# Graph attention layer over 100,000 edges with sorted per-node sums

A Trainium2 kernel in raw Bass, and a series of changes to it. Each change is traced through the code, then its result is given.

The edges form 784 tiles of 128, in 98 groups of eight; SP streams their rows into 14 slots of `feed`, the vector engine and the PE score them, the scalar engine takes the exponential and scales the rows, and Pool scatters them into `ordered` in node order. The PE, the vector engine and the scalar engine walk the Python list `PLAN`, which mixes counting and ranking of five chunks with the feeding of groups. The `pairs` entries then read sorted rows into `back`, the PE sums them with one-hot matmuls in PSUM, and the vector engine adds the sums into `acc`. A last loop handles the 49 node windows seven at a time, one PSUM bank per window. All order between engines comes from counted semaphores; `pool_set`, for example, counts 25 setup instructions of Pool.

## The kernel

This version passes the check below. Parts that the changes do not touch are left out, as marked.

~~~python
from contextlib import ExitStack
import numpy as np
import concourse.bass as bass
from concourse import mybir
ALU = mybir.AluOpType
ACT = mybir.ActivationFunctionType
F32 = mybir.dt.float32
BF16 = mybir.dt.bfloat16
I16 = mybir.dt.int16
I32 = mybir.dt.int32
U32 = mybir.dt.uint32
AX_X = mybir.AxisListType.X
ENGINE = mybir.EngineType
P = 128
NODES, EDGES, FEAT = 6250, 100000, 128
EPS = 1e-5
SLOPE = 0.2
TINY = 1e-12
WINDOWS = -(-NODES // P)
BUCKETS = WINDOWS + 1
LAST_ROWS = NODES - (WINDOWS - 1) * P
COLS = EDGES // P
TAIL = EDGES - COLS * P
GT = 8
RG = 7
RT = GT * RG
ROUNDS = -(-(COLS + 1) // RT)
TILES = ROUNDS * RT
GROUPS = ROUNDS * RG
LAST_FULL = COLS - (GROUPS - 1) * GT
CHUNKS = [2, 4, 4, 2, 2]
assert sum(CHUNKS) == ROUNDS and RT >= BUCKETS - 1
FIRST = [sum(CHUNKS[:c]) for c in range(len(CHUNKS))]
STEP_ROUND = [FIRST[c] + c for c in range(len(CHUNKS))]
STEP_ROUNDS = ROUNDS + len(CHUNKS)
STEPS = STEP_ROUNDS * RG
MAXT = max(CHUNKS) * RT
SLOTS = 2 * RG
ROW = FEAT + 4
PROB, SRC = FEAT, FEAT + 1
SPAN = 9
ACT_PAIRS = 4
BB = 10
ADD_LAG = 2
PER_BANK = 3
NO_CHECK = "the table's entries are clamped on chip"
FETCH = 5
AHEAD = 4
BLOCKS = -(-TILES // P)
PLAN = [
    ("count", 0), ("stats",), ("rank", 0), ("nodes",), ("feed", 0, 1), ("feed", 1, 1), ("feed", 2, 12),
    ("count", 1), ("rank", 1), ("feed", 14, 12), ("count", 2), ("feed", 26, 4), ("rank", 2),
    ("feed", 30, 5), ("count", 3), ("rank", 3), ("feed", 35, 7), ("count", 4), ("rank", 4), ("feed", 42, 5),
    ("pairs", 0, 0, 3, 47, 4), ("pairs", 1, 0, 5, 59, 3), ("pairs", 2, 0, 5, 74, 4),
    ("pairs", 3, 0, 1, 94, 3), ("pairs", 3, 1, 2, 97, 1), ("pairs", 3, 2, 3, 98, 0), ("pairs", 4, 0, 3, 98, 0),
]
def stretches(c, r0, r1):
    cuts = {r0, r1} | {r for r in (CHUNKS[c] - 1, CHUNKS[c]) if r0 < r < r1}
    if c == 0 and r0 == 0:
        cuts.add(1)
    cuts = sorted(cuts)
    return list(zip(cuts, cuts[1:]))
def run_feeds(engine, g0, n, feed_group):
    if n == 1:
        feed_group(g0)
    else:
        with engine.Fori(g0, g0 + n) as g:
            feed_group(g)
def run_pairs(engine, c, r0, r1, g0, per, step, feed_group):
    after = {(j + 1) * RG // per - 1: j for j in range(per)}
    for lo, hi in stretches(c, r0, r1):
        def body(r):
            for k in range(RG):
                step(c, r, k)
                if k in after:
                    feed_group(g0 - per * r0 + per * r + after[k])
        if hi - lo == 1:
            body(lo)
        else:
            with engine.Fori(lo, hi) as r:
                body(r)
def early(c):
    return 0 < c < len(CHUNKS) - 1
def hot_buffer(k):
    return 2 if k == RG - 1 else k % 2
def gnn_kernel(nc, x, src, edge_attr, a, a_2, out):
    ctx = ExitStack()
    with ctx:
        def sb(name, shape, dt):
            return ctx.enter_context(nc.sbuf_tensor(name, shape, dt))
        def sem(name):
            return ctx.enter_context(nc.semaphore(name))
        ordered = nc.dram_tensor("ordered_rows", [TILES * P, ROW], F32, kind="Internal").ap()
        self_part = nc.dram_tensor("self_part", [P, WINDOWS * ROW], F32, kind="Internal").ap()
        places = nc.dram_tensor("places", [TILES, P], BF16, kind="Internal").ap()
# ... lines 96 to 157 left out
        psum = ctx.enter_context(nc.psum_tensor("psum", [P, 8 * 512], F32))
        psum_sets = psum[:, 0:6 * 512].rearrange("p (s b f) -> p s b f", s=2, b=3)
        SCORES, RANKS = 6, 7
        def bank(b, lo, n, rows=P):
            return psum[0:rows, b * 512 + lo:b * 512 + lo + n]
# ... lines 163 to 180 left out
        feed_g = feed[:, :].rearrange("p (g r) -> p g r", r=GT * ROW)
        back_g = back[:, :].rearrange("p (g r) -> p g r", r=GT * ROW)
        edge_cols = edge_attr[0:COLS * P, :].rearrange("(p t) f -> p t f", t=COLS)
        ordered_g = ordered.rearrange("(g p u) r -> g p (u r)", p=P, u=GT)
        acc_w = acc[:, :].rearrange("p (w r) -> p w r", r=ROW)
        fin_x = feed[:, WINDOWS * ROW:2 * WINDOWS * ROW].rearrange("p (w r) -> p w r", r=ROW)
        stage = hots[:, 0:RG, :]
        stageT = hots[:, RG:2 * RG, :]
        def x_windows(dst):
            whole = x[0:(WINDOWS - 1) * P, :].rearrange("(w p) f -> p w f", p=P)
            return ((dst[:, 0:WINDOWS - 1, 0:FEAT], whole),
                    (dst[0:LAST_ROWS, WINDOWS - 1, 0:FEAT], x[(WINDOWS - 1) * P:NODES, :]))
        HOT, PRODUCT, ADD = 0, 32, 64
        LAST_WIN, LAST_SLOT = (BUCKETS - 1) * ROW, (SLOTS * GT - 1) * ROW
        MOST = {HOT: (LAST_WIN, LAST_SLOT), PRODUCT: (LAST_SLOT, 5 * 512 + (PER_BANK - 1) * (FEAT + 1)),
                ADD: (LAST_WIN, LAST_SLOT)}
        def load_pairs(engine, S, what, lo, n):
            got = []
            for at in range(2 * lo, 2 * (lo + n), 10):
                _, vals = nc.values_load_multi_w_load_instructions(
                    table[what:what + 1, bass.ds(S * (2 * GT) + at, min(10, 2 * (lo + n) - at))], engines=[engine],
                    min_val=0, max_val=max(MOST[what]), skip_runtime_bounds_check_because=NO_CHECK)
                got += vals
            first, second = (
                [nc.s_assert_within(v, 0, most, skip_runtime_bounds_check_because=NO_CHECK) for v in got[e::2]]
                for e, most in enumerate(MOST[what]))
            return first, second
        def step_no(c, r, k):
            return (STEP_ROUND[c] + r) * RG + k
        def row_tags(slot):
            return feed_g[:, bass.ds(slot, 1), :].rearrange("p g (u r) -> p (g u) r", r=ROW)
        block = ctx.enter_context(nc.Block())
        @block.sync
        def _(sp):
            def load(g, slot, k):
                sp.dma_start(row_tags(slot)[:, :, 0:FEAT], edge_cols[:, bass.ds(g * GT, GT), :])\
                  .then_inc(load_sem[k], 16)
            def load_places(g, k):
                rows = places[bass.ds(g * GT, GT), :].rearrange("(a t) p -> a (t p)", a=1)
                sp.dma_start(place_rows[:, k, :], rows.to_broadcast([P, GT * P])).then_inc(place_sem[k], 16)
            sp.dma_start(src_row[:, 0:COLS], src[0:COLS * P].rearrange("(p t) -> p t", t=COLS)).then_inc(src_loaded, 16)
            sp.wait_ge(pool_set, 1)
            sp.dma_start(src_row[0:TAIL, COLS:COLS + 1],
                         src[COLS * P:EDGES].rearrange("(p t) -> p t", t=1)).then_inc(src_loaded, 16)
            for dst, part in x_windows(acc_w):
                if dst.shape[0] < P:
                    sp.wait_ge(pool_set, 3)
                sp.dma_start(dst, part).then_inc(x_loaded, 16)
            for k in range(RG):
                load(k, k, k)
            sp.wait_ge(placeT_copied, BLOCKS)
            for b in range(BLOCKS):
                n = min(P, TILES - b * P)
                sp.dma_start(places[b * P:b * P + n, :], placeT[0:n, b * P:(b + 1) * P]).then_inc(place_stored, 16)
            sp.wait_ge(place_stored, 16 * BLOCKS)
            for k in range(AHEAD):
                load_places(k, k)
            def pass_on(r, k, first, last=False):
                g = r * RG + k
                sp.wait_ge(load_sem[k], 16 * (r + 1))
                sp.wait_ge(place_sem[k], 16 * (r + 1))
                sp.sem_inc(landed, 1)
                if last and k + AHEAD >= RG:
                    return
                if not first or k + AHEAD >= RG:
                    sp.wait_ge(leaky_done, g + AHEAD - RG + 1)
                load_places(g + AHEAD, (k + AHEAD) % RG)
            for k in range(RG):
                pass_on(0, k, True)
                load(RG + k, RG + k, k)
            with sp.Fori(1, ROUNDS - 2) as r:
                for k in range(RG):
                    pass_on(r, k, False)
                    sp.wait_ge(scattered[k], 16 * GT * r)
                    load((r + 1) * RG + k, ((r + 1) % 2) * RG + k, k)
            r = ROUNDS - 2
            for k in range(RG):
                pass_on(r, k, False)
                sp.wait_ge(scattered[k], 16 * GT * r)
                slot = ((r + 1) % 2) * RG + k
                if k < RG - 1:
                    load((r + 1) * RG + k, slot, k)
                else:
                    last = feed_g[:, slot, :].rearrange("p (u r) -> p u r", r=ROW)
                    sp.dma_start(last[:, 0:LAST_FULL, 0:FEAT],
                                 edge_cols[:, COLS - LAST_FULL:COLS, :]).then_inc(load_sem[k], 16)
                    sp.wait_ge(load_sem[k], 16 * (r + 2))
                    sp.dma_start(last[0:TAIL, LAST_FULL, 0:FEAT], edge_attr[COLS * P:EDGES, :]).then_inc(load_sem[k], 16)
                    sp.wait_ge(load_sem[k], 16 * (r + 3))
            for k in range(RG):
                pass_on(ROUNDS - 1, k, False, last=True)
            for k in range(RG):
                sp.wait_ge(scattered[k], 16 * GT * ROUNDS)
            sp.wait_ge(self_saved, 16)
            sp.dma_start(feed[:, 0:WINDOWS * ROW], self_part).then_inc(final_loaded, 16)
            for dst, part in x_windows(fin_x):
                sp.dma_start(dst, part).then_inc(final_loaded, 16)
            out_w = out[0:(WINDOWS - 1) * P, :].rearrange("(w p) f -> p w f", p=P)
            for i in range(WINDOWS // RG):
                sp.wait_ge(result_done, RG * (i + 1))
                n = RG if i < WINDOWS // RG - 1 else RG - 1
                sp.dma_start(out_w[:, RG * i:RG * i + n, :], fin_x[:, RG * i:RG * i + n, 0:FEAT]).then_inc(stored, 16)
            sp.dma_start(out[(WINDOWS - 1) * P:NODES, :], fin_x[0:LAST_ROWS, WINDOWS - 1, 0:FEAT]).then_inc(stored, 16)
            sp.wait_ge(stored, 16 * (WINDOWS // RG + 1))
        @block.gpsimd
        def _(pool):
            pool.memset(src_row[:, COLS:TILES], WINDOWS * P).then_inc(pool_set, 1)
            pool.memset(acc_w[:, :, FEAT:ROW], 0.0).then_inc(pool_set, 1)
            pool.memset(acc_w[:, WINDOWS - 1, 0:FEAT], 0.0).then_inc(pool_set, 1)
            pool.iota(bucket_no[:, :], [[1, BUCKETS]], base=0, channel_multiplier=0,
                      allow_small_or_imprecise_dtypes=True).then_inc(pool_set, 1)
            pool.iota(bucket_no_bf[:, :], [[1, BUCKETS]], base=0, channel_multiplier=0,
                      allow_small_or_imprecise_dtypes=True).then_inc(pool_set, 1)
            pool.iota(lane[:, :], [[1, 1]], base=0, channel_multiplier=1,
                      allow_small_or_imprecise_dtypes=True).then_inc(pool_set, 1)
            pool.memset(below[:, :], 1.0).then_inc(pool_set, 1)
            pool.memset(above[:, :], 1.0).then_inc(pool_set, 1)
            pool.memset(ident[:, :], 0.0).then_inc(pool_set, 1)
            pool.memset(ident_bf[:, :], 0.0).then_inc(pool_set, 1)
            pool.memset(ones_bf[:, :], 1.0).then_inc(pool_set, 1)
            pool.memset(ones_row, 1.0).then_inc(pool_set, 1)
            pool.memset(ends[:, :], 0.0).then_inc(pool_set, 1)
            pool.memset(eps_col[:, :], EPS).then_inc(pool_set, 1)
            pool.memset(score_parts[:, :, :], 0.0).then_inc(pool_set, 1)
            pool.memset(zeros[:, :], 0.0).then_inc(pool_set, 1)
            pool.wait_ge(pool_set, 16)
            pool.affine_select(out=below[:, :], in_=below[:, :], compare_op=ALU.is_gt, fill=0.0, base=0,
                               pattern=[[1, P]], channel_multiplier=-1).then_inc(pool_set, 1)
            pool.affine_select(out=above[:, :], in_=above[:, :], compare_op=ALU.is_gt, fill=0.0, base=0,
                               pattern=[[-1, P]], channel_multiplier=1).then_inc(pool_set, 1)
            for m in (ident, ident_bf):
                pool.affine_select(out=m[:, :], in_=m[:, :], compare_op=ALU.not_equal, fill=1.0, base=0,
                                   pattern=[[-1, P]], channel_multiplier=1).then_inc(pool_set, 1)
            pool.iota(pair_no[:, :], [[1, MAXT + RT]], base=0, channel_multiplier=0,
                      allow_small_or_imprecise_dtypes=True).then_inc(pool_set, 1)
            pool.iota(psum_set[:, 0:(MAXT + RT) // (2 * GT) * 2 * GT], [[0, (MAXT + RT) // (2 * GT)], [3 * 512, 2], [0, GT]],
                      base=0, channel_multiplier=0, allow_small_or_imprecise_dtypes=True).then_inc(pool_set, 1)
            pool.iota(psum_set[:, (MAXT + RT) // (2 * GT) * 2 * GT:], [[3 * 512, (GT + (MAXT + RT) % (2 * GT)) // GT], [0, GT]],
                      base=0, channel_multiplier=0, allow_small_or_imprecise_dtypes=True).then_inc(pool_set, 1)
            tags = feed[:, :].rearrange("p (n r) -> p n r", r=ROW)
            pool.memset(tags[:, :, FEAT:ROW], 0.0).then_inc(pool_set, 1)
            pool.iota(node_id[:, :], [[P, BUCKETS], [1, ROW]], base=0, channel_multiplier=0,
                      allow_small_or_imprecise_dtypes=True).then_inc(pool_set, 1)
            def scatter_round(r, parity):
                for k in range(RG):
                    slot = parity * RG + k
                    pool.wait_ge(fed, r * RG + k + 1)
                    if not isinstance(r, int) or r > 0:
                        pool.wait_ge(scattered[k], r * (16 * GT))
                    pool.sem_inc(released, 1)
                    for u in range(GT):
                        n = slot * GT + u
                        pool.indirect_dma_start(
                            out=ordered, out_offset=bass.IndirectOffsetOnAxis(ap=dest[:, n:n + 1], axis=0),
                            in_=feed[:, n * ROW:(n + 1) * ROW], in_offset=None,
                        ).then_inc(scattered[k], 16)
            scatter_round(0, 0)
            scatter_round(1, 1)
            with pool.Fori(1, ROUNDS // 2) as i:
                scatter_round(2 * i, 0)
                scatter_round(2 * i + 1, 1)
        @block.scalar
        def _(act):
# ... lines 344 to 349 left out
            act.wait_ge(weights_step, 1)
            act.copy(A1w[:, 0:FEAT], bank(SCORES, 128, P)).then_inc(weights_copied, 1)
            act.copy(A2T[:, :], bank(SCORES, 256, P)).then_inc(weights_copied, 1)
            act.copy(a2_wide, bank(SCORES, 384, P)).then_inc(weights_copied, 1)
            act.wait_ge(weights_step, 2)
            act.copy(A1w[:, FEAT:FEAT + 1], bank(SCORES, 0, 1)).then_inc(weights_copied, 1)
            act.copy(edge_w[:, :], bank(SCORES, P, P)).then_inc(weights_copied, 1)
            def nodes():
                act.wait_ge(var_done, 1)
                act.activation(rstd[:, :], moments[:, :, 1], ACT.Sqrt, bias=eps_col[:, :]).then_inc(std_done, 1)
                act.wait_ge(rstd_done, 1)
                with act.Fori(0, WINDOWS // RG) as i:
                    for k in range(RG):
                        w = RG * i + k
                        act.activation(stage[:, k, :], acc[:, bass.ds(w * ROW, FEAT)], ACT.Relu,
                                       bias=moments[:, bass.ds(w, 1), 0:1].rearrange("p w m -> p (w m)"))\
                           .then_inc(centred_done, 1)
                    for k in range(RG):
                        act.wait_ge(centredT_done, RG * i + k + 1)
                        act.copy(stageT[:, k, :], bank(k, 0, P)).then_inc(centredT_copied, 1)
                    for k in range(RG):
                        w = RG * i + k
                        act.wait_ge(self_done, w + 1)
                        act.activation(acc[:, bass.ds(w * ROW, FEAT + 1)], bank(k, P, FEAT + 1), ACT.Copy,
                                       scale=rstd[:, bass.ds(w, 1)]).then_inc(self_copied, 1)
                act.wait_ge(self_copied, WINDOWS)
                act.dma_start(self_part, acc[:, 0:WINDOWS * ROW]).then_inc(self_saved, 16)
            def scale_rows(g):
                tags = row_tags(g % SLOTS)
                act.wait_ge(leaky_done, g + 1)
                act.activation(tags[:, :, PROB], leaky[:, bass.ds(g % 2, 1), :].rearrange("p a t -> p (a t)"),
                               ACT.Exp, scale=-1.0).then_inc(prob_done, 1)
                act.activation(tags[:, :, SRC], src16[:, bass.ds(g * GT, GT)], ACT.Copy).then_inc(tagged, 1)
                act.activation(dest[:, bass.ds((g % SLOTS) * GT, GT)], src_row[:, bass.ds(g * GT, GT)], ACT.Copy)
                act.wait_ge(prob_done, g + 1)
                for u in range(GT):
                    emb = tags[:, u, 0:FEAT]
                    last = act.activation(emb, emb, ACT.Copy, scale=tags[:, u, PROB:PROB + 1])
                last.then_inc(fed, 1)
            def feed_group(g):
                if not isinstance(g, int) or g > 0:
                    scale_rows(g - 1)
                if isinstance(g, int) and g == GROUPS - 1:
                    scale_rows(g)
            def read_back(c, r, k):
                g = (FIRST[c] + r) * RG + k
                act.dma_start(back_g[:, bass.ds(((FIRST[c] + r) % 2) * RG + k, 1), :],
                              ordered_g[bass.ds(g, 1), :, :].rearrange("g p r -> p g r")).then_inc(back_sem[k], 16)
            def scattered_chunk(c):
                for q in range(RG):
                    act.wait_ge(scattered[q], 16 * GT * (FIRST[c] + CHUNKS[c]))
            def start_chunk(c):
                if early(c):
                    return
                if c == 0:
                    act.wait_ge(table_done, len(CHUNKS))
                    act.wait_ge(pool_set, 25)
                else:
                    act.wait_ge(step_done, STEP_ROUND[c] * RG)
                scattered_chunk(c)
                for q in range(FETCH):
                    read_back(c, 0, q)
            def step(c, r, k):
# ... lines 413 to 424 left out
                if not isinstance(r, int) or r < n:
                    act.wait_ge(back_sem[k], 16 * (FIRST[c] + r + 1))
                if not isinstance(S, int) or S > 0:
                    act.wait_ge(act_hot, ACT_PAIRS * S)
# ... lines 429 to 454 left out
        def _(pe):
# ... lines 456 to 464 left out
            pe.transpose(bank(SCORES, 256, P), a_sb[:, FEAT:2 * FEAT], ident[:, :])
            pe.matmul(bank(SCORES, 384, P), a2_row, ones_row, start=True, stop=True).then_inc(weights_step, 1)
            pe.wait_ge(weights_copied, 3)
            pe.matmul(bank(SCORES, 0, 1), a_sb[:, 0:FEAT], a2_wide[:, 0:1], start=True, stop=True)
            pe.matmul(bank(SCORES, P, P), a2_wide, a_sb[:, FEAT:2 * FEAT], start=True, stop=True)\
              .then_inc(weights_step, 1)
            def rank_sums(c):
                pe.wait_ge(ends_done, c + 1)
                pe.matmul(bank(RANKS, 0, BUCKETS), below[:, :], ends[:, 1:BUCKETS + 1], start=True, stop=False)
                pe.matmul(bank(RANKS, 0, BUCKETS), above[:, :], ends[:, 0:BUCKETS], start=False, stop=True)
                pe.matmul(bank(RANKS, 64, 1, BUCKETS), ends[:, 0:BUCKETS], ones_bf[:, 0:1], start=True, stop=True)\
                  .then_inc(shift_done, 1)
            def pick_sums(c, i):
                tiles = CHUNKS[c] * RT
                first = isinstance(i, int) and i == 0
                for k in range(BB):
                    pe.wait_ge(picks_done, c * BUCKETS + i * BB + k + 1)
                    pe.matmul(bank(RANKS, P, tiles), ident[:, :], picked[:, k * tiles:(k + 1) * tiles],
                              start=first and k == 0, stop=k == BB - 1, skip_group_check=True)\
                      .then_inc(picks_added, 1)
            def table_sums(c):
                npairs = CHUNKS[c] * RT + RT
                pe.wait_ge(started_done, c + 1)
                pe.matmul(bank(RANKS, P, npairs, 65), ones_bf[0:BUCKETS, 0:65], started[:, 0:npairs],
                          start=True, stop=True).then_inc(pairs_done, 1)
            def products(i):
                for k in range(RG):
                    pe.wait_ge(centred_done, RG * i + k + 1)
                    pe.transpose(bank(k, 0, P), stage[:, k, :], ident[:, :]).then_inc(centredT_done, 1)
                for k in range(RG):
                    pe.wait_ge(centredT_copied, RG * i + k + 1)
                    pe.matmul(bank(k, P, FEAT + 1), stageT[:, k, :], A1w[:, :], start=True, stop=True)\
                      .then_inc(self_done, 1)
            def look_up(g):
                pe.wait_ge(place_hot_done, g + 1)
                for u in range(GT):
                    for part in range(3):
                        last = pe.matmul(bank(SCORES, u * BUCKETS, BUCKETS), place_hot[:, u * P:(u + 1) * P],
                                         score_parts[:, part, :], start=part == 0, stop=part == 2)
                last.then_inc(node_scores, 1)
            def feed_group(g):
                if not isinstance(g, int) or g < GROUPS - 1:
                    look_up(g + 1)
            def step(c, r, k):
                S = step_no(c, r, k)
# ... lines 510 to 521 left out
                                     back[:, bass.ds(slots[u], FEAT + 1)], start=False, stop=u == GT - 1,
                                     skip_group_check=True)
                last.then_inc(step_done, 1)
            for what, *at in PLAN:
                if what == "count":
                    rank_sums(at[0])
                elif what == "rank" and at[0] == 0:
                    pe.wait_ge(weights_copied, 5)
                    products(0)
                    pick_sums(0, 0)
                    with pe.Fori(1, BUCKETS // BB) as i:
                        products(i)
                        pick_sums(0, i)
                    table_sums(0)
                    with pe.Fori(BUCKETS // BB, WINDOWS // RG) as i:
                        products(i)
                elif what == "rank":
                    pick_sums(at[0], 0)
                    with pe.Fori(1, BUCKETS // BB) as i:
                        pick_sums(at[0], i)
                    table_sums(at[0])
                elif what == "nodes":
                    look_up(0)
                elif what == "feed":
                    run_feeds(pe, *at, feed_group)
                elif what == "pairs":
                    run_pairs(pe, *at, step, feed_group)
            pe.wait_ge(acc_done, STEPS)
            def last_products(i):
                for k in range(RG):
                    pe.wait_ge(scaled_done, RG * i + k + 1)
                    if not isinstance(i, int) or i > 0:
                        pe.wait_ge(result_done, RG * (i - 1) + k + 1)
                    pe.transpose(bank(k, 0, P), stage[:, k, :], ident[:, :]).then_inc(scaledT_done, 1)
                for k in range(RG):
                    pe.wait_ge(scaledT_copied, RG * i + k + 1)
                    pe.matmul(bank(k, P, P), stageT[:, k, :], A2T[:, :], start=True, stop=True).then_inc(out_ready, 1)
            last_products(0)
            with pe.Fori(1, WINDOWS // RG) as i:
                last_products(i)
        @block.vector
        def _(dve):
            made = [0]
            def done(ins):
                made[0] += 1
                ins.then_inc(vec, 1)
                dve.wait_ge(vec, made[0])
# ... lines 569 to 571 left out
            tmp = picked[:, 0:TILES].bitcast(I32)
            dve.tensor_scalar(tmp, src_row[:, :], 7, None, ALU.arith_shift_right).then_inc(vec, 1)
            dve.wait_ge(vec, 2)
            made[0] = 2
            done(dve.tensor_copy(bucket[:, :], tmp))
            done(dve.tensor_scalar(tmp, src_row[:, :], P - 1, None, ALU.bitwise_and))
            dve.tensor_copy(place_bf, tmp).then_inc(place_made, 1)
            dve.wait_ge(place_made, 1)
            def count_chunk(c):
                t0, tiles = FIRST[c] * RT, CHUNKS[c] * RT
                flat = BUCKETS * tiles
                shape = [P, BUCKETS, tiles]
                dve.tensor_tensor(hot[:, 0:flat].rearrange("p (b t) -> p b t", t=tiles),
                                  bucket[:, t0:t0 + tiles].rearrange("p (a t) -> p a t", a=1).to_broadcast(shape),
                                  bucket_no_bf[:, :].rearrange("p (b a) -> p b a", a=1).to_broadcast(shape),
                                  ALU.is_equal).then_inc(hots_done, 1)
                dve.wait_ge(hots_done, c + 1)
                done(dve.tensor_tensor_scan(count[:, 0:flat], hot[:, 0:flat], hot[:, 0:flat], 0.0, ALU.add, ALU.max))
                by_bucket = count[:, 0:flat].rearrange("p (b t) -> p b t", t=tiles)
                dve.tensor_copy(ends[:, 1:BUCKETS + 1], by_bucket[:, :, tiles - 1]).then_inc(ends_done, 1)
            def rank_chunk(c):
                t0, tiles = FIRST[c] * RT, CHUNKS[c] * RT
                dve.wait_ge(shift_done, c + 1)
                done(dve.tensor_scalar(shift[:, :], bank(RANKS, 0, BUCKETS), -1.0, None, ALU.add))
                def pick(i, k, first):
                    at = bass.ds((i * BB + k) * tiles, tiles)
                    n = c * BUCKETS + i * BB + k
                    if not first:
                        dve.wait_ge(picks_added, n - BB + 1)
                    dve.scalar_tensor_tensor(out=picked[:, k * tiles:(k + 1) * tiles], in0=count[:, at],
                                             scalar=shift[:, bass.ds(i * BB + k, 1)], in1=hot[:, at],
                                             op0=ALU.add, op1=ALU.mult).then_inc(picks_done, 1)
                for k in range(BB):
                    pick(0, k, c == 0)
                with dve.Fori(1, BUCKETS // BB) as i:
                    for k in range(BB):
                        pick(i, k, False)
                dve.wait_ge(picks_added, (c + 1) * BUCKETS)
                ri, pa, pb, pc = (v[:, 0:tiles] for v in (rank_i, part_a, part_b, part_c))
                done(dve.tensor_copy(ri, bank(RANKS, P, tiles)))
                low, mid = (P - 1).bit_length(), (GT - 1).bit_length()
                dve.tensor_scalar(pa, ri, low + mid, low + mid, ALU.arith_shift_right, ALU.logical_shift_left)\
                   .then_inc(vec, 1)
# ... lines 615 to 646 left out
                row = float(ROW)
                dve.tensor_scalar(pairs[HOT:HOT + 1, :, 0], win[HOT:HOT + 1], row, None, ALU.mult).then_inc(vec, 1)
                dve.tensor_scalar(pairs[HOT:HOT + 1, :, 1], tile[HOT:HOT + 1], row, None, ALU.mult).then_inc(vec, 1)
                dve.tensor_scalar(pairs[PRODUCT:PRODUCT + 1, :, 0], tile[PRODUCT:PRODUCT + 1], row, None, ALU.mult)\
                   .then_inc(vec, 1)
                dve.tensor_scalar(adds[:, :, 0], steps[ADD:ADD + 1, :, 0], row, None, ALU.mult).then_inc(vec, 1)
                dve.tensor_scalar(own[:, :, taken, 0], steps[ADD:ADD + 1, :, ACT_PAIRS:], row, None, ALU.mult)\
                   .then_inc(vec, 1)
                dve.tensor_scalar(own[:, :, taken, 1], since[ADD:ADD + 1, :, ACT_PAIRS:], row, None, ALU.mult)\
                   .then_inc(vec, 1)
                made[0] += 6
                dve.wait_ge(vec, made[0])
                dve.wait_ge(pool_set, 23)
                done(dve.tensor_tensor(since, steps, steps[:, :, 0:1].to_broadcast([65, npairs // GT, GT]), ALU.subtract))
                done(dve.tensor_scalar(adds[:, :, 1], since[ADD:ADD + 1, :, GT - 1], row, None, ALU.mult))
                wide = FEAT + 1
                done(dve.tensor_scalar(wrap, tile, float(PER_BANK), float(512 - PER_BANK * wide), ALU.is_ge, ALU.mult))
                done(dve.tensor_scalar(win, tile, float(2 * PER_BANK), float(512 - PER_BANK * wide), ALU.is_ge, ALU.mult))
                done(dve.tensor_tensor(wrap, wrap, win, ALU.add))
                done(dve.tensor_tensor(wrap, wrap, psum_set[:, (s0 % 2) * GT:(s0 % 2) * GT + npairs], ALU.add))
                done(dve.scalar_tensor_tensor(out=wrap, in0=tile, scalar=float(wide), in1=wrap, op0=ALU.mult, op1=ALU.add))
                dve.tensor_copy(pairs[PRODUCT:PRODUCT + 1, :, 1], wrap[PRODUCT:PRODUCT + 1]).then_inc(table_done, 1)
                dve.wait_ge(table_done, c + 1)
            def node_stats():
                dve.wait_ge(x_loaded, 32)
                dve.wait_ge(pool_set, 24)
                for w in range(WINDOWS):
                    dve.bn_stats(stats[:, w * 6:(w + 1) * 6], acc[:, w * ROW:w * ROW + FEAT]).then_inc(stats_done, 1)
                dve.wait_ge(stats_done, WINDOWS)
                both = stats.rearrange("p (w s) -> p w s", s=6)
                mean, var, half_gap = moments[:, :, 0], moments[:, :, 1], kept[:, :]
                dve.tensor_tensor(mean, both[:, :, 1], both[:, :, 4], ALU.add).then_inc(vec, 1)
                dve.tensor_tensor(half_gap, both[:, :, 1], both[:, :, 4], ALU.subtract).then_inc(vec, 1)
                dve.tensor_tensor(var, both[:, :, 2], both[:, :, 5], ALU.add).then_inc(vec, 1)
                made[0] += 3
                dve.wait_ge(vec, made[0])
                done(dve.tensor_scalar(mean, mean, -0.5, None, ALU.mult))
                done(dve.tensor_scalar(half_gap, half_gap, 0.5, None, ALU.mult))
                done(dve.tensor_tensor(half_gap, half_gap, half_gap, ALU.mult))
                dve.scalar_tensor_tensor(out=var, in0=var, scalar=1.0 / FEAT, in1=half_gap, op0=ALU.mult,
                                         op1=ALU.add).then_inc(var_done, 1)
                dve.wait_ge(std_done, 1)
                dve.reciprocal(rstd[:, :], rstd[:, :]).then_inc(rstd_done, 1)
            def nodes():
                dve.wait_ge(self_copied, WINDOWS)
                full, rest = acc_w[:, 0:WINDOWS, FEAT], score_rest[:, 0:WINDOWS]
                done(dve.tensor_copy(score_parts[:, 0, 0:WINDOWS], full))
                done(dve.tensor_tensor(rest, full, score_parts[:, 0, 0:WINDOWS], ALU.subtract))
                done(dve.tensor_copy(score_parts[:, 1, 0:WINDOWS], rest))
                done(dve.tensor_tensor(rest, rest, score_parts[:, 1, 0:WINDOWS], ALU.subtract))
                dve.tensor_copy(score_parts[:, 2, 0:WINDOWS], rest).then_inc(parts_done, 1)
                dve.wait_ge(parts_done, 1)
                dve.wait_ge(weights_copied, 5)
                start_group(0)
            def start_group(g):
                slot = g % SLOTS
                dve.wait_ge(landed, g + 1)
                dve.tensor_scalar(place_hot[:, :], place_rows[:, bass.ds(g % RG, 1), :].rearrange("p a n -> p (a n)"),
                                  lane[:, :], None, ALU.is_equal).then_inc(place_hot_done, 1)
                dve.tensor_copy(window[:, :], bucket[:, bass.ds(g * GT, GT)]).then_inc(window_copied, 1)
                for u in range(GT):
                    dve.scalar_tensor_tensor(out=junk[:, u, :],
                                             in0=feed[:, bass.ds((slot * GT + u) * ROW, FEAT)],
                                             scalar=1.0, in1=edge_w[:, :], op0=ALU.mult, op1=ALU.mult,
                                             accum_out=edge_score[:, u:u + 1]).then_inc(edge_dots, 1)
            def end_group(g):
# ... lines 713 to 720 left out
                if not isinstance(g, int) or g > 0:
                    dve.wait_ge(leaky_done, g)
                dve.tensor_tensor(zed[:, :], node_part[:, :], edge_score[:, :], ALU.add).then_inc(zed_done, 1)
                dve.wait_ge(zed_done, g + 1)
                if not isinstance(g, int) or g > 1:
                    dve.wait_ge(prob_done, g - 1)
                dve.scalar_tensor_tensor(out=leaky[:, bass.ds(g % 2, 1), :].rearrange("p a t -> p (a t)"),
                                         in0=zed[:, :], scalar=SLOPE, in1=zed[:, :],
                                         op0=ALU.mult, op1=ALU.max).then_inc(leaky_done, 1)
            def feed_group(g):
                end_group(g)
                if not isinstance(g, int) or g < GROUPS - 1:
                    start_group(g + 1)
            def add_step(S, first_win, others):
# ... lines 735 to 738 left out
                def wait():
                    dve.wait_ge(step_done, S + 1)
                    if not isinstance(S, int) or S > 0:
                        dve.wait_ge(acc_done, S)
# ... lines 743 to 745 left out
                wait()
                dve.tensor_tensor(sums[:, 0], sums[:, 0], new[:, 0], ALU.add).then_inc(acc_done, 1)
            def step(c, r, k):
                S = step_no(c, r, k)
                lag = not isinstance(S, int) or S >= ADD_LAG
                if isinstance(S, int) and S == 0:
                    dve.wait_ge(self_saved, 16)
                    dve.memset(acc[:, :], 0.0).then_inc(acc_zero, 1)
                    dve.wait_ge(acc_zero, 1)
                    dve.wait_ge(pool_set, 25)
                skip = 0 if lag else 1
                wins, slots = load_pairs(ENGINE.DVE, S, ADD, skip, 1 + GT - ACT_PAIRS - skip)
                if lag:
                    add_step(S - ADD_LAG, wins.pop(0), slots.pop(0))
                if not isinstance(r, int) or r < CHUNKS[c]:
                    dve.wait_ge(back_sem[k], 16 * (FIRST[c] + r + 1))
                for u in range(ACT_PAIRS, GT):
                    dve.tensor_scalar(hots[:, hot_buffer(k) * GT + u, :], node_id[:, bass.ds(wins[u - ACT_PAIRS], P)],
# ... lines 764 to 784 left out
            done(dve.tensor_tensor(denom[:, :], denom[:, :], total, ALU.add))
            dve.reciprocal(inv[:, :], denom[:, :]).then_inc(inv_done, 1)
            dve.wait_ge(inv_done, 1)
            done(dve.tensor_tensor(kept[:, :], total, inv[:, :], ALU.mult))
            dve.wait_ge(final_loaded, 48)
            with dve.Fori(0, WINDOWS // RG) as i:
                for k in range(RG):
                    w = RG * i + k
                    xw = feed[:, bass.ds((WINDOWS + w) * ROW, FEAT)]
                    dve.scalar_tensor_tensor(out=xw, in0=feed[:, bass.ds(w * ROW, FEAT)],
                                             scalar=kept[:, bass.ds(w, 1)], in1=xw, op0=ALU.mult,
                                             op1=ALU.add).then_inc(self_added, 1)
                for k in range(RG):
                    w = RG * i + k
                    xw = feed[:, bass.ds((WINDOWS + w) * ROW, FEAT)]
                    dve.wait_ge(out_ready, w + 1)
                    dve.wait_ge(self_added, w + 1)
                    dve.tensor_tensor(xw, xw, bank(k, P, P), ALU.add).then_inc(result_done, 1)
_INS = [("x", F32), ("src", I32), ("edge_attr_128", F32), ("L0_gnn_a", F32), ("L0_gnn_a_2", F32)]
def kernel(x, src, dst, edge_attr_128, L0_gnn_a, L0_gnn_a_2):
    import concourse.bacc as bacc
    from concourse.bass_utils import run_bass_kernel_spmd
    nc = bacc.Bacc("TRN2", target_bir_lowering=False, num_devices=1, dynamic_dma_scratch_size=8192)
    given = {"x": x, "src": src, "edge_attr_128": edge_attr_128, "L0_gnn_a": L0_gnn_a, "L0_gnn_a_2": L0_gnn_a_2}
    arrays, args = {}, []
    for name, dt in _INS:
        arr = np.ascontiguousarray(given[name])
        arrays[f"in_{name}"] = arr
        args.append(nc.dram_tensor(f"in_{name}", arr.shape, dt, kind="ExternalInput").ap())
    args.append(nc.dram_tensor("out_0", (NODES, FEAT), F32, kind="ExternalOutput").ap())
    gnn_kernel(nc, *args)
    r = run_bass_kernel_spmd(nc, [arrays], core_ids=[0])
    return r.results[0]["out_0"]
~~~

## The check

Each version is built for the chip and then run in the instruction-level simulator with its race detector on. The run must end, and the outputs must be finite and agree with the reference within bounds. A version can fail by a data race (a PSUM bank conflict among them), a semaphore race, a deadlock, NaN or inf, wrong values, a read of memory that it has not written, or a refusal by the build. The simulator fills memory that was never written with NaN and refuses most reads of bytes that still belong to an earlier tile.

## Change 1, to the kernel above

~~~diff
--- before.py
+++ after.py
@@ -579,13 +579,13 @@
             dve.wait_ge(place_made, 1)
             def count_chunk(c):
                 t0, tiles = FIRST[c] * RT, CHUNKS[c] * RT
+                with dve.Fori(0, BUCKETS // BB) as i:
+                    for k in range(BB):
+                        dve.tensor_scalar(hot[:, bass.ds((i * BB + k) * tiles, tiles)], bucket[:, t0:t0 + tiles],
+                                          bucket_no[:, bass.ds(i * BB + k, 1)], None, ALU.is_equal)\
+                           .then_inc(hots_done, 1)
+                dve.wait_ge(hots_done, BUCKETS * (c + 1))
                 flat = BUCKETS * tiles
-                shape = [P, BUCKETS, tiles]
-                dve.tensor_tensor(hot[:, 0:flat].rearrange("p (b t) -> p b t", t=tiles),
-                                  bucket[:, t0:t0 + tiles].rearrange("p (a t) -> p a t", a=1).to_broadcast(shape),
-                                  bucket_no_bf[:, :].rearrange("p (b a) -> p b a", a=1).to_broadcast(shape),
-                                  ALU.is_equal).then_inc(hots_done, 1)
-                dve.wait_ge(hots_done, c + 1)
                 done(dve.tensor_tensor_scan(count[:, 0:flat], hot[:, 0:flat], hot[:, 0:flat], 0.0, ALU.add, ALU.max))
                 by_bucket = count[:, 0:flat].rearrange("p (b t) -> p b t", t=tiles)
                 dve.tensor_copy(ends[:, 1:BUCKETS + 1], by_bucket[:, :, tiles - 1]).then_inc(ends_done, 1)
@@ -656,7 +656,7 @@
                    .then_inc(vec, 1)
                 made[0] += 6
                 dve.wait_ge(vec, made[0])
-                dve.wait_ge(pool_set, 23)
+                dve.wait_ge(pool_set, 22)
                 done(dve.tensor_tensor(since, steps, steps[:, :, 0:1].to_broadcast([65, npairs // GT, GT]), ALU.subtract))
                 done(dve.tensor_scalar(adds[:, :, 1], since[ADD:ADD + 1, :, GT - 1], row, None, ALU.mult))
                 wide = FEAT + 1
~~~

The single broadcast `tensor_tensor` that fills `hot` becomes a loop of `tensor_scalar` compares against `bucket_no`, `hots_done` counts one per bucket, and the table's `pool_set` wait drops from 23 to 22. Two things are to be checked: whether `hots_done` at `BUCKETS * (c + 1)` covers every write of `hot` before the scan, and whether both `iota` writes of `psum_set` are ordered before `wrap` reads it.

`dve.Fori(0, BUCKETS // BB)` makes 50 // 10 = 5 trips of ten compares, and each compare fills one block of `tiles` columns of `hot` and raises `hots_done` once. After chunk c all increments together make 50(c + 1), exactly what `dve.wait_ge(hots_done, BUCKETS * (c + 1))` asks, so no compare is outstanding when `tensor_tensor_scan` reads `hot`. The next chunk overwrites `hot` only after `picks_added` has reached `(c + 1) * BUCKETS`, which needs every pick finished. `bucket_no` is Pool's fourth increment, one before the `bucket_no_bf` that the old compare read, so whatever ordered that read orders this one.

The two `iota` writes of `psum_set` are increments 22 and 23, so a wait of 22 by itself leaves the second one out. `PLAN` places `("stats",)` ahead of `("rank", 0)`, and `node_stats` has `dve.wait_ge(pool_set, 24)`. The Trainium skill, page "PSUM — Partial Sum Buffer", states that the GpSimd queue is strict FIFO, so 24 counts include both writes. The vector engine has passed that wait before it forms its first `wrap`.

Verdict: it passes the check.

Result: the version passed the check.

## Change 2, to the kernel above

~~~diff
--- before.py
+++ after.py
@@ -547,18 +547,13 @@
                 elif what == "pairs":
                     run_pairs(pe, *at, step, feed_group)
             pe.wait_ge(acc_done, STEPS)
-            def last_products(i):
+            with pe.Fori(0, WINDOWS // RG) as i:
                 for k in range(RG):
                     pe.wait_ge(scaled_done, RG * i + k + 1)
-                    if not isinstance(i, int) or i > 0:
-                        pe.wait_ge(result_done, RG * (i - 1) + k + 1)
                     pe.transpose(bank(k, 0, P), stage[:, k, :], ident[:, :]).then_inc(scaledT_done, 1)
                 for k in range(RG):
                     pe.wait_ge(scaledT_copied, RG * i + k + 1)
                     pe.matmul(bank(k, P, P), stageT[:, k, :], A2T[:, :], start=True, stop=True).then_inc(out_ready, 1)
-            last_products(0)
-            with pe.Fori(1, WINDOWS // RG) as i:
-                last_products(i)
         @block.vector
         def _(dve):
             made = [0]
~~~

The tensor engine's `last_products` function becomes one `Fori` over all iterations, and its wait on `result_done` is dropped. Two things are to be checked: whether the vector engine's read of `bank(k, P, P)` is ordered before the next iteration writes bank `k`, and whether the scalar engine's copy out of `bank(k, 0, P)` is ordered before the next transpose into it.

`bank(k, 0, P)` and `bank(k, P, P)` are columns 0–127 and 128–255 of the same bank k on all 128 partitions. The vector engine reads the second part in `dve.tensor_tensor(xw, xw, bank(k, P, P), ALU.add)`, after `out_ready`, and reports the end of the read through `result_done`. The PE's next trip begins with `pe.wait_ge(scaled_done, RG * i + k + 1)`, which announces rows in `stage`, and then transposes into bank 0. The vector engine's last loop raises only `self_added` and `result_done`, and the only printed waiter left on `result_done` is SP's store loop. The transpose of trip 1 can therefore write bank 0 while trip 0's add still reads it. The columns differ, but the Trainium skill, page "PSUM — Partial Sum Buffer", states that two engines on one bank and quadrant collide even at disjoint columns.

The copies out of `bank(k, 0, P)` are covered: the second loop waits for `scaledT_copied` up to `RG * i + 7` before the next trip starts. The next matmul could also overwrite columns 128–255 unread, but the transpose into bank 0 comes before it, with nothing ordering it behind the read.

Verdict: it fails with a data race.

Result: the version failed with a data race.

~~~text
PsumBankConflict: PSUM bank conflict (core 0): PE WRITE(psum) and the earlier DVE READ(psum) both use PSUM bank 0, partitions 0-31, and nothing orders them: the earlier instruction is DVE instruction #3141 and engine PE is only synchronized with DVE instructions through #3132. Two engines may not access one 2048-byte PSUM bank within the same 32-partition quadrant at the same time, reads included and whether or not their bytes overlap (here partitions 0-127 on DVE and 0-127 on PE): the bank is one single-ported RAM per partition and the hardware does not arbitrate. On trn2 the NEFF runs to completion and NRT reports TRAINIUM_NC_ERROR_TYPE_PSUM_COLLISION (NRT_EXEC_COMPLETED_WITH_ERR, code 1004), a colliding read can return corrupted data and a colliding Activation or DVE write is mostly dropped; measured for every pairing of a PE write, an Activation read or write and a DVE read or write in one block, clean across quadrants and across banks. Order the two with a semaphore wait, or put them on different banks. (neuron-cc's scheduler fences such pairs, in a pass concourse does not run; Tile serializes the accesses to each PSUM bank.)
[cut]
~~~

## Change 3, to the kernel above

~~~diff
--- before.py
+++ after.py
@@ -28,7 +28,7 @@
 TILES = ROUNDS * RT
 GROUPS = ROUNDS * RG
 LAST_FULL = COLS - (GROUPS - 1) * GT
-CHUNKS = [2, 4, 4, 2, 2]
+CHUNKS = [2, 4, 4, 3, 1]
 assert sum(CHUNKS) == ROUNDS and RT >= BUCKETS - 1
 FIRST = [sum(CHUNKS[:c]) for c in range(len(CHUNKS))]
 STEP_ROUND = [FIRST[c] + c for c in range(len(CHUNKS))]
@@ -48,11 +48,11 @@
 AHEAD = 4
 BLOCKS = -(-TILES // P)
 PLAN = [
-    ("count", 0), ("stats",), ("rank", 0), ("nodes",), ("feed", 0, 1), ("feed", 1, 1), ("feed", 2, 12),
+    ("stats",), ("count", 0), ("rank", 0), ("nodes",), ("feed", 0, 1), ("feed", 1, 1), ("feed", 2, 12),
     ("count", 1), ("rank", 1), ("feed", 14, 12), ("count", 2), ("feed", 26, 4), ("rank", 2),
     ("feed", 30, 5), ("count", 3), ("rank", 3), ("feed", 35, 7), ("count", 4), ("rank", 4), ("feed", 42, 5),
-    ("pairs", 0, 0, 3, 47, 4), ("pairs", 1, 0, 5, 59, 3), ("pairs", 2, 0, 5, 74, 4),
-    ("pairs", 3, 0, 1, 94, 3), ("pairs", 3, 1, 2, 97, 1), ("pairs", 3, 2, 3, 98, 0), ("pairs", 4, 0, 3, 98, 0),
+    ("pairs", 0, 0, 3, 47, 4), ("pairs", 1, 0, 5, 59, 4), ("pairs", 2, 0, 5, 79, 3),
+    ("pairs", 3, 0, 1, 94, 4), ("pairs", 3, 1, 4, 98, 0), ("pairs", 4, 0, 2, 98, 0),
 ]
 def stretches(c, r0, r1):
     cuts = {r0, r1} | {r for r in (CHUNKS[c] - 1, CHUNKS[c]) if r0 < r < r1}
@@ -80,7 +80,7 @@
             with engine.Fori(lo, hi) as r:
                 body(r)
 def early(c):
-    return 0 < c < len(CHUNKS) - 1
+    return 0 < c < len(CHUNKS) - 2
 def hot_buffer(k):
     return 2 if k == RG - 1 else k % 2
 def gnn_kernel(nc, x, src, edge_attr, a, a_2, out):
@@ -272,6 +272,7 @@
             for k in range(RG):
                 sp.wait_ge(scattered[k], 16 * GT * ROUNDS)
             sp.wait_ge(self_saved, 16)
+            sp.wait_ge(back_sem[RG - 1], 16 * ROUNDS)
             sp.dma_start(feed[:, 0:WINDOWS * ROW], self_part).then_inc(final_loaded, 16)
             for dst, part in x_windows(fin_x):
                 sp.dma_start(dst, part).then_inc(final_loaded, 16)
@@ -525,15 +526,17 @@
             for what, *at in PLAN:
                 if what == "count":
                     rank_sums(at[0])
+                elif what == "stats":
+                    pe.wait_ge(weights_copied, 5)
+                    with pe.Fori(0, 2) as i:
+                        products(i)
                 elif what == "rank" and at[0] == 0:
-                    pe.wait_ge(weights_copied, 5)
-                    products(0)
-                    pick_sums(0, 0)
-                    with pe.Fori(1, BUCKETS // BB) as i:
-                        products(i)
+                    for i in range(BUCKETS // BB):
                         pick_sums(0, i)
+                        if i % 2 == 0:
+                            products(2 + i // 2)
                     table_sums(0)
-                    with pe.Fori(BUCKETS // BB, WINDOWS // RG) as i:
+                    with pe.Fori(3 + (BUCKETS // BB - 1) // 2, WINDOWS // RG) as i:
                         products(i)
                 elif what == "rank":
                     pick_sums(at[0], 0)
@@ -541,6 +544,7 @@
                         pick_sums(at[0], i)
                     table_sums(at[0])
                 elif what == "nodes":
+                    pe.wait_ge(parts_done, 1)
                     look_up(0)
                 elif what == "feed":
                     run_feeds(pe, *at, feed_group)
@@ -593,19 +597,13 @@
                 t0, tiles = FIRST[c] * RT, CHUNKS[c] * RT
                 dve.wait_ge(shift_done, c + 1)
                 done(dve.tensor_scalar(shift[:, :], bank(RANKS, 0, BUCKETS), -1.0, None, ALU.add))
-                def pick(i, k, first):
-                    at = bass.ds((i * BB + k) * tiles, tiles)
-                    n = c * BUCKETS + i * BB + k
-                    if not first:
+                for b in range(BUCKETS):
+                    n, k, at = c * BUCKETS + b, b % BB, slice(b * tiles, (b + 1) * tiles)
+                    if n >= BB:
                         dve.wait_ge(picks_added, n - BB + 1)
                     dve.scalar_tensor_tensor(out=picked[:, k * tiles:(k + 1) * tiles], in0=count[:, at],
-                                             scalar=shift[:, bass.ds(i * BB + k, 1)], in1=hot[:, at],
+                                             scalar=shift[:, b:b + 1], in1=hot[:, at],
                                              op0=ALU.add, op1=ALU.mult).then_inc(picks_done, 1)
-                for k in range(BB):
-                    pick(0, k, c == 0)
-                with dve.Fori(1, BUCKETS // BB) as i:
-                    for k in range(BB):
-                        pick(i, k, False)
                 dve.wait_ge(picks_added, (c + 1) * BUCKETS)
                 ri, pa, pb, pc = (v[:, 0:tiles] for v in (rank_i, part_a, part_b, part_c))
                 done(dve.tensor_copy(ri, bank(RANKS, P, tiles)))
@@ -688,6 +686,8 @@
                 dve.wait_ge(std_done, 1)
                 dve.reciprocal(rstd[:, :], rstd[:, :]).then_inc(rstd_done, 1)
             def nodes():
+                dve.wait_ge(weights_copied, 5)
+                start_group(0)
                 dve.wait_ge(self_copied, WINDOWS)
                 full, rest = acc_w[:, 0:WINDOWS, FEAT], score_rest[:, 0:WINDOWS]
                 done(dve.tensor_copy(score_parts[:, 0, 0:WINDOWS], full))
@@ -695,9 +695,6 @@
                 done(dve.tensor_copy(score_parts[:, 1, 0:WINDOWS], rest))
                 done(dve.tensor_tensor(rest, rest, score_parts[:, 1, 0:WINDOWS], ALU.subtract))
                 dve.tensor_copy(score_parts[:, 2, 0:WINDOWS], rest).then_inc(parts_done, 1)
-                dve.wait_ge(parts_done, 1)
-                dve.wait_ge(weights_copied, 5)
-                start_group(0)
             def start_group(g):
                 slot = g % SLOTS
                 dve.wait_ge(landed, g + 1)
~~~

`CHUNKS`, `PLAN` and `early` are rearranged, statistics move first, `products` interleave with `pick_sums`, the picks are unrolled, `start_group(0)` moves earlier, and waits on `parts_done` and `back_sem` are added. Two things are to be checked: whether `look_up(0)` writes bank `SCORES` only after the last `products` result is copied out, and whether each chunk's `read_back` waits only on `scattered` counts reachable by then.

`SCORES` is bank 6, and `products` uses banks 0 to 6. Its trips are 0 and 1 under `stats`, 2, 3 and 4 beside `pick_sums`, then 5 and 6 from `pe.Fori(5, 7)`: all 49 windows. `start_group(0)` now raises `place_hot_done` before the windows are copied out. The added `pe.wait_ge(parts_done, 1)` stands before `look_up(0)`, and the vector engine raises `parts_done` only after `dve.wait_ge(self_copied, WINDOWS)` and the `score_parts` writes. Bank 6 is therefore free. `start_group(0)` itself waits on SP and the weights, so no circle forms.

Each round adds 128 to `scattered[q]`. Before `pairs` 0, 46 groups are scaled; chunk 0 needs 14 and chunk 1 needs 42. Chunk 2 needs 70: `pairs` 1 feeds at k = 0, 2, 4, 6 instead of 1, 3, 6, so it never lags the kernel above. Chunk 3 is no longer early and needs 91; the entries before it scale 93. `("pairs", 3, 0, 1, 94, 4)` runs with integer r and feeds 94–97, so chunk 4 finds all 98. SP's wait for 16 · 14 on `back_sem` equals what the last round's steps ask.

Verdict: it passes the check.

Result: the version passed the check.

## Change 4, on top of change 3

~~~diff
--- before.py
+++ after.py
@@ -28,7 +28,7 @@
 TILES = ROUNDS * RT
 GROUPS = ROUNDS * RG
 LAST_FULL = COLS - (GROUPS - 1) * GT
-CHUNKS = [2, 4, 4, 3, 1]
+CHUNKS = [2, 4, 4, 2, 2]
 assert sum(CHUNKS) == ROUNDS and RT >= BUCKETS - 1
 FIRST = [sum(CHUNKS[:c]) for c in range(len(CHUNKS))]
 STEP_ROUND = [FIRST[c] + c for c in range(len(CHUNKS))]
@@ -52,7 +52,7 @@
     ("count", 1), ("rank", 1), ("feed", 14, 12), ("count", 2), ("feed", 26, 4), ("rank", 2),
     ("feed", 30, 5), ("count", 3), ("rank", 3), ("feed", 35, 7), ("count", 4), ("rank", 4), ("feed", 42, 5),
     ("pairs", 0, 0, 3, 47, 4), ("pairs", 1, 0, 5, 59, 4), ("pairs", 2, 0, 5, 79, 3),
-    ("pairs", 3, 0, 1, 94, 4), ("pairs", 3, 1, 4, 98, 0), ("pairs", 4, 0, 2, 98, 0),
+    ("pairs", 3, 0, 1, 94, 3), ("pairs", 3, 1, 2, 97, 1), ("pairs", 3, 2, 3, 98, 0), ("pairs", 4, 0, 3, 98, 0),
 ]
 def stretches(c, r0, r1):
     cuts = {r0, r1} | {r for r in (CHUNKS[c] - 1, CHUNKS[c]) if r0 < r < r1}
@@ -80,7 +80,7 @@
             with engine.Fori(lo, hi) as r:
                 body(r)
 def early(c):
-    return 0 < c < len(CHUNKS) - 2
+    return 0 < c < len(CHUNKS) - 1
 def hot_buffer(k):
     return 2 if k == RG - 1 else k % 2
 def gnn_kernel(nc, x, src, edge_attr, a, a_2, out):
@@ -184,6 +184,8 @@
         ordered_g = ordered.rearrange("(g p u) r -> g p (u r)", p=P, u=GT)
         acc_w = acc[:, :].rearrange("p (w r) -> p w r", r=ROW)
         fin_x = feed[:, WINDOWS * ROW:2 * WINDOWS * ROW].rearrange("p (w r) -> p w r", r=ROW)
+        fin_self = feed[:, 0:WINDOWS * ROW].rearrange("p (w r) -> p w r", r=ROW)
+        last_banks = psum[:, 0:RG * 512].rearrange("p (k f) -> p k f", f=512)[:, :, P:2 * P]
         stage = hots[:, 0:RG, :]
         stageT = hots[:, RG:2 * RG, :]
         def x_windows(dst):
@@ -785,18 +787,14 @@
             done(dve.tensor_tensor(kept[:, :], total, inv[:, :], ALU.mult))
             dve.wait_ge(final_loaded, 48)
             with dve.Fori(0, WINDOWS // RG) as i:
-                for k in range(RG):
-                    w = RG * i + k
-                    xw = feed[:, bass.ds((WINDOWS + w) * ROW, FEAT)]
-                    dve.scalar_tensor_tensor(out=xw, in0=feed[:, bass.ds(w * ROW, FEAT)],
-                                             scalar=kept[:, bass.ds(w, 1)], in1=xw, op0=ALU.mult,
-                                             op1=ALU.add).then_inc(self_added, 1)
-                for k in range(RG):
-                    w = RG * i + k
-                    xw = feed[:, bass.ds((WINDOWS + w) * ROW, FEAT)]
-                    dve.wait_ge(out_ready, w + 1)
-                    dve.wait_ge(self_added, w + 1)
-                    dve.tensor_tensor(xw, xw, bank(k, P, P), ALU.add).then_inc(result_done, 1)
+                mine, whole = (v[:, bass.ds(RG * i, RG), 0:FEAT] for v in (fin_self, fin_x))
+                share = kept[:, bass.ds(RG * i, RG)].rearrange("p (w a) -> p w a", a=1).to_broadcast([P, RG, FEAT])
+                dve.tensor_tensor(mine, mine, share, ALU.mult).then_inc(self_added, 1)
+                dve.wait_ge(self_added, 2 * i + 1)
+                dve.tensor_tensor(whole, whole, mine, ALU.add).then_inc(self_added, 1)
+                dve.wait_ge(out_ready, RG * i + RG)
+                dve.wait_ge(self_added, 2 * i + 2)
+                dve.tensor_tensor(whole, whole, last_banks, ALU.add).then_inc(result_done, RG)
 _INS = [("x", F32), ("src", I32), ("edge_attr_128", F32), ("L0_gnn_a", F32), ("L0_gnn_a_2", F32)]
 def kernel(x, src, dst, edge_attr_128, L0_gnn_a, L0_gnn_a_2):
     import concourse.bacc as bacc
~~~

`CHUNKS`, `early` and the last `PLAN` entries change, and the final loop handles seven windows per instruction through `fin_self` and `last_banks`, raising `result_done` by `RG`. Two things are to be checked: whether every read of `last_banks` falls between its seven `out_ready` counts and the next writes of those banks, and whether the groups `early` chunk 3 reads back are fed before its `scattered` wait.

`last_banks` is columns 128–255 of banks 0 to 6. The vector engine reads it after `dve.wait_ge(out_ready, RG * i + RG)`, which needs all seven matmuls of trip i, and each of these waited for `scaledT_copied`, so the scalar engine has left those banks. The add raises `result_done` from 7i to 7i + 7 only when it completes. In trip i + 1 the PE waits for 7i + k + 1 before each transpose, and all seven values lie above 7i, so no bank is written during the read. `self_added` rises by two per trip, matching the waits `2 * i + 1` and `2 * i + 2`; SP's waits are multiples of seven.

Chunk 3 covers rounds 10 and 11, so its `scattered` wait needs groups 0–83. `pairs` 1 ends at group 78, and `pairs` 2 adds three per round: `feed_group(84)` falls in r = 1 at k = 6 and scales group 83. Chunk 3's first rows go to `back` slots of parity 10 % 2 = 0, which hold round 8, chunk 2's r = 2, so their fetch follows that round. Pool's scatters wait only on `fed` and earlier `scattered` counts, so the wait is met.

Verdict: it passes the check.

Result: the version passed the check.

## Change 5, on top of change 4

~~~diff
--- before.py
+++ after.py
@@ -669,7 +669,7 @@
                 dve.wait_ge(table_done, c + 1)
             def node_stats():
                 dve.wait_ge(x_loaded, 32)
-                dve.wait_ge(pool_set, 24)
+                dve.wait_ge(pool_set, 23)
                 for w in range(WINDOWS):
                     dve.bn_stats(stats[:, w * 6:(w + 1) * 6], acc[:, w * ROW:w * ROW + FEAT]).then_inc(stats_done, 1)
                 dve.wait_ge(stats_done, WINDOWS)
@@ -688,8 +688,6 @@
                 dve.wait_ge(std_done, 1)
                 dve.reciprocal(rstd[:, :], rstd[:, :]).then_inc(rstd_done, 1)
             def nodes():
-                dve.wait_ge(weights_copied, 5)
-                start_group(0)
                 dve.wait_ge(self_copied, WINDOWS)
                 full, rest = acc_w[:, 0:WINDOWS, FEAT], score_rest[:, 0:WINDOWS]
                 done(dve.tensor_copy(score_parts[:, 0, 0:WINDOWS], full))
@@ -697,6 +695,9 @@
                 done(dve.tensor_copy(score_parts[:, 1, 0:WINDOWS], rest))
                 done(dve.tensor_tensor(rest, rest, score_parts[:, 1, 0:WINDOWS], ALU.subtract))
                 dve.tensor_copy(score_parts[:, 2, 0:WINDOWS], rest).then_inc(parts_done, 1)
+                dve.wait_ge(parts_done, 1)
+                dve.wait_ge(weights_copied, 5)
+                start_group(0)
             def start_group(g):
                 slot = g % SLOTS
                 dve.wait_ge(landed, g + 1)
~~~

The `pool_set` wait in `node_stats` drops from 24 to 23, and `start_group(0)` moves to the end of `nodes()`, after `parts_done`. Two things are to be checked: whether the Pool's `memset` of the tag columns of `feed` is ordered before `scale_rows` writes `PROB` and `SRC` there, and whether `look_up(0)` still gets both `parts_done` and `place_hot_done` without a circular wait.

Counted down Pool's block, `pool_set` stands at 20 after the `affine_select` calls and at 23 after the second `psum_set` write. `pool.memset(tags[:, :, FEAT:ROW], 0.0)`, over all 112 rows of `feed`, is the 24th increment. The other printed vector wait before the pairs asks 23, and the waits of 25 stand in the first pairs step and in `start_chunk`. `acc`'s own Pool writes are increments 2 and 3, so the step from 23 to 24 in front of `bn_stats` guarded `feed` and nothing else, which suggests that the view `stats`, the first thing written behind the wait, lies in `feed`.

With 23 the vector engine enters `bn_stats`, which writes the view `stats`, while the memset may still be writing `feed`, and nothing orders the two writes. The scalar engine, which takes its order from the vector engine, inherits the gap: `scale_rows(0)` waits for `leaky_done` and then writes `PROB` and `SRC`, two columns the memset zeroes. `landed` reports only DMA loads.

`look_up(0)` waits for `parts_done` and `place_hot_done`. The vector engine raises the first, then runs `start_group(0)`, which needs only `weights_copied` and SP's `landed`, so no circle closes. The memset of `feed` remains unordered against the writes behind the lowered wait.

Verdict: it fails with a data race.

Result: the version failed with a data race.

~~~text
RaceCondition: Single-core race (core 0)
WRITE(feed) without proper synchronization with prior op WRITE(feed) which is Pool instruction #29, but this WRITE is only synchronized with Pool instructions through #28.
Prior Instruction I-498 :  PL Memset out=[dt.float32@feed_set+128:[[14784, 128], [132, 112], [1, 4]]] mode=Const constant=0  update:S[pool_set]++1
Current Instruction I-25862 : DVE BNStats out=[dt.float32@feed_set+14514:[[14784, 128], [1, 6]]] in=[dt.float32@acc_set+2772:[[7656, 128], [1, 128]]]  update:S[stats_done]++1
~~~

## Change 6, on top of change 3

~~~diff
--- before.py
+++ after.py
@@ -28,7 +28,7 @@
 TILES = ROUNDS * RT
 GROUPS = ROUNDS * RG
 LAST_FULL = COLS - (GROUPS - 1) * GT
-CHUNKS = [2, 4, 4, 3, 1]
+CHUNKS = [2, 4, 4, 2, 2]
 assert sum(CHUNKS) == ROUNDS and RT >= BUCKETS - 1
 FIRST = [sum(CHUNKS[:c]) for c in range(len(CHUNKS))]
 STEP_ROUND = [FIRST[c] + c for c in range(len(CHUNKS))]
@@ -52,7 +52,7 @@
     ("count", 1), ("rank", 1), ("feed", 14, 12), ("count", 2), ("feed", 26, 4), ("rank", 2),
     ("feed", 30, 5), ("count", 3), ("rank", 3), ("feed", 35, 7), ("count", 4), ("rank", 4), ("feed", 42, 5),
     ("pairs", 0, 0, 3, 47, 4), ("pairs", 1, 0, 5, 59, 4), ("pairs", 2, 0, 5, 79, 3),
-    ("pairs", 3, 0, 1, 94, 4), ("pairs", 3, 1, 4, 98, 0), ("pairs", 4, 0, 2, 98, 0),
+    ("pairs", 3, 0, 1, 94, 3), ("pairs", 3, 1, 2, 97, 1), ("pairs", 3, 2, 3, 98, 0), ("pairs", 4, 0, 3, 98, 0),
 ]
 def stretches(c, r0, r1):
     cuts = {r0, r1} | {r for r in (CHUNKS[c] - 1, CHUNKS[c]) if r0 < r < r1}
@@ -80,7 +80,7 @@
             with engine.Fori(lo, hi) as r:
                 body(r)
 def early(c):
-    return 0 < c < len(CHUNKS) - 2
+    return 0 < c < len(CHUNKS) - 1
 def hot_buffer(k):
     return 2 if k == RG - 1 else k % 2
 def gnn_kernel(nc, x, src, edge_attr, a, a_2, out):
@@ -184,6 +184,8 @@
         ordered_g = ordered.rearrange("(g p u) r -> g p (u r)", p=P, u=GT)
         acc_w = acc[:, :].rearrange("p (w r) -> p w r", r=ROW)
         fin_x = feed[:, WINDOWS * ROW:2 * WINDOWS * ROW].rearrange("p (w r) -> p w r", r=ROW)
+        fin_self = feed[:, 0:WINDOWS * ROW].rearrange("p (w r) -> p w r", r=ROW)
+        last_banks = psum[:, 0:RG * 512].rearrange("p (k f) -> p k f", f=512)[:, :, P:2 * P]
         stage = hots[:, 0:RG, :]
         stageT = hots[:, RG:2 * RG, :]
         def x_windows(dst):
~~~

`CHUNKS` returns to a final split of two and two, `early` again includes chunk 3, the last `PLAN` entries are redivided, and the views `fin_self` and `last_banks` are added without a use. Two things are to be checked: whether the groups chunk 3 reads back are fed before its early `scattered` wait, and whether the `pairs` entries feed every remaining group once, the last with a Python integer.

`early(3)` is 0 < 3 < 4, so chunk 3 is fetched during chunk 2's pairs. It covers rounds 10 and 11, and its `scattered` count of 16 · 8 · 12 needs groups 0–83. Each `feed_group(g)` with g > 0 scales group g - 1 on the scalar engine. `pairs` 1 ends at 78 and `pairs` 2 adds three per round, so group 83 is scaled by `feed_group(84)` in r = 1 at k = 6. Chunk 3's first rows land in `back` slots of parity 0, filled by round 8, chunk 2's r = 2, so their fetch comes later. Before round r, groups through 78 + 3r are entered, against 73 + 4r in the kernel above with the same chunk 3: no fewer in any of rounds 0–4.

The `feed` entries end at 46. The pairs add 47–58, 59–78, 79–93 and 94–96. `("pairs", 3, 1, 2, 97, 1)` has one stretch of length one, so `body(1)` gets an integer and calls `feed_group(97 - 1 + 1 + 0)` at k = 6. The scalar engine then issues both `scale_rows(96)` and `scale_rows(97)`, and the PE starts no group 98. Chunk 4, not early, waits for 14 rounds after that and finds all 98 groups fed.

Verdict: it passes the check.

Result: the version passed the check.

## Change 7, on top of change 3

~~~diff
--- before.py
+++ after.py
@@ -667,7 +667,7 @@
                 dve.wait_ge(table_done, c + 1)
             def node_stats():
                 dve.wait_ge(x_loaded, 32)
-                dve.wait_ge(pool_set, 24)
+                dve.wait_ge(pool_set, 23)
                 for w in range(WINDOWS):
                     dve.bn_stats(stats[:, w * 6:(w + 1) * 6], acc[:, w * ROW:w * ROW + FEAT]).then_inc(stats_done, 1)
                 dve.wait_ge(stats_done, WINDOWS)
@@ -686,8 +686,6 @@
                 dve.wait_ge(std_done, 1)
                 dve.reciprocal(rstd[:, :], rstd[:, :]).then_inc(rstd_done, 1)
             def nodes():
-                dve.wait_ge(weights_copied, 5)
-                start_group(0)
                 dve.wait_ge(self_copied, WINDOWS)
                 full, rest = acc_w[:, 0:WINDOWS, FEAT], score_rest[:, 0:WINDOWS]
                 done(dve.tensor_copy(score_parts[:, 0, 0:WINDOWS], full))
@@ -695,6 +693,9 @@
                 done(dve.tensor_copy(score_parts[:, 1, 0:WINDOWS], rest))
                 done(dve.tensor_tensor(rest, rest, score_parts[:, 1, 0:WINDOWS], ALU.subtract))
                 dve.tensor_copy(score_parts[:, 2, 0:WINDOWS], rest).then_inc(parts_done, 1)
+                dve.wait_ge(parts_done, 1)
+                dve.wait_ge(weights_copied, 5)
+                start_group(0)
             def start_group(g):
                 slot = g % SLOTS
                 dve.wait_ge(landed, g + 1)
~~~

The `pool_set` wait in `node_stats` drops from 24 to 23, and `start_group(0)` moves behind the `score_parts` writes and `parts_done` in `nodes()`. Two things are to be checked: whether `look_up(0)` still gets both `parts_done` and `place_hot_done` without a circular wait, and whether the Pool's `memset` of the tag columns of `feed` is ordered before `scale_rows` writes those columns.

The PE reaches `look_up(0)` after `pe.wait_ge(parts_done, 1)` and then needs `place_hot_done` at 1. In `nodes()` the vector engine waits for `self_copied` at 49, which the PE's earlier `products` and the scalar engine supply, raises `parts_done`, and goes on to `start_group(0)`. That needs `weights_copied` at 5 and SP's `landed`, neither of which depends on `look_up(0)`. Both counts arrive and no circle closes.

Pool's increments put the two `psum_set` writes at 22 and 23 and `pool.memset(tags[:, :, FEAT:ROW], 0.0)` at 24. That memset writes columns 128–131 of every row of `feed`. The wait in `node_stats` now asks 23, the table's wait also asks 23, and the waits of 25 come only with the pairs. Nothing printed between holds any engine for the 24th.

The vector engine therefore starts `bn_stats` into the view `stats` with no order against the memset. Its input `acc` needed only counts 2 and 3 from Pool, so the 24 had protected `feed`, which suggests that `stats` lies there and that these two writes meet. The scalar engine's chain through `leaky_done` carries no more, so `scale_rows(0)` can also write `PROB` and `SRC` before the memset zeroes them.

Verdict: it fails with a data race.

Result: the version failed with a data race.

~~~text
RaceCondition: Single-core race (core 0)
WRITE(feed) without proper synchronization with prior op WRITE(feed) which is Pool instruction #29, but this WRITE is only synchronized with Pool instructions through #28.
Prior Instruction I-498 :  PL Memset out=[dt.float32@feed_set+128:[[14784, 128], [132, 112], [1, 4]]] mode=Const constant=0  update:S[pool_set]++1
Current Instruction I-25863 : DVE BNStats out=[dt.float32@feed_set+14514:[[14784, 128], [1, 6]]] in=[dt.float32@acc_set+2772:[[7656, 128], [1, 128]]]  update:S[stats_done]++1
~~~

## Change 8, on top of change 3

~~~diff
--- before.py
+++ after.py
@@ -28,7 +28,7 @@
 TILES = ROUNDS * RT
 GROUPS = ROUNDS * RG
 LAST_FULL = COLS - (GROUPS - 1) * GT
-CHUNKS = [2, 4, 4, 3, 1]
+CHUNKS = [2, 4, 4, 2, 2]
 assert sum(CHUNKS) == ROUNDS and RT >= BUCKETS - 1
 FIRST = [sum(CHUNKS[:c]) for c in range(len(CHUNKS))]
 STEP_ROUND = [FIRST[c] + c for c in range(len(CHUNKS))]
@@ -48,11 +48,11 @@
 AHEAD = 4
 BLOCKS = -(-TILES // P)
 PLAN = [
-    ("stats",), ("count", 0), ("rank", 0), ("nodes",), ("feed", 0, 1), ("feed", 1, 1), ("feed", 2, 12),
+    ("count", 0), ("stats",), ("rank", 0), ("nodes",), ("feed", 0, 1), ("feed", 1, 1), ("feed", 2, 12),
     ("count", 1), ("rank", 1), ("feed", 14, 12), ("count", 2), ("feed", 26, 4), ("rank", 2),
-    ("feed", 30, 5), ("count", 3), ("rank", 3), ("feed", 35, 7), ("count", 4), ("rank", 4), ("feed", 42, 5),
-    ("pairs", 0, 0, 3, 47, 4), ("pairs", 1, 0, 5, 59, 4), ("pairs", 2, 0, 5, 79, 3),
-    ("pairs", 3, 0, 1, 94, 4), ("pairs", 3, 1, 4, 98, 0), ("pairs", 4, 0, 2, 98, 0),
+    ("feed", 30, 5), ("count", 3), ("rank", 3), ("feed", 35, 7), ("count", 4), ("rank", 4), ("feed", 42, 4),
+    ("pairs", 0, 0, 3, 46, 4), ("pairs", 1, 0, 5, 58, 4), ("pairs", 2, 0, 5, 78, 4),
+    ("pairs", 3, 0, 3, 98, 0), ("pairs", 4, 0, 3, 98, 0),
 ]
 def stretches(c, r0, r1):
     cuts = {r0, r1} | {r for r in (CHUNKS[c] - 1, CHUNKS[c]) if r0 < r < r1}
~~~

`CHUNKS` ends in two and two, `PLAN` counts chunk 0 before the statistics, and all remaining groups are fed by the end of chunk 2's pairs. Two things are to be checked: whether group `GROUPS - 1` reaches `feed_group` as a Python integer so that its `scale_rows` is issued, and whether each engine's waits around the swapped `count` and `stats` entries have producers that can run first.

The `feed` entries now end at 45, and the pairs add 46–57, 58–77 and 78–97. For `("pairs", 2, 0, 5, 78, 4)`, `stretches` cuts at 3 and 4, since `CHUNKS[2]` is 4, and the last stretch (4, 5) calls `body(4)` with an integer. At k = 6 this gives `feed_group(78 + 16 + 3)`, the integer 97, so the scalar engine issues `scale_rows(97)` and no engine starts group 98. Chunks 3 and 4 are not early and come after all 98 groups. Chunk 2 needs 70 groups scaled: `feed_group(70)` falls at r = 3, k = 0, where the kernel above reaches it at r = 3, k = 6.

The PE's `rank_sums(0)` waits for `ends_done`, which `count_chunk(0)` raises after waiting only on vector counts. The vector engine then runs `node_stats`: `x_loaded` comes from SP, `pool_set` at 24 from Pool, and `std_done` from the scalar engine after `var_done`. `rstd_done` lets the scalar engine raise `centred_done` for the PE's first two `products`. `rank_chunk(0)` waits for `shift_done`, which `rank_sums(0)` has already been issued to raise. Each wait has a producer ahead of it.

Verdict: it passes the check.

Result: the version passed the check.
